# A change to a kernel

A Trainium2 kernel in raw Bass. Each change is traced through the code before it is run; then its result is given, and at the end why.

## The inputs

From the reference program:

~~~python
kernel_name = 'mk_adj_preln_d2_adj_r2_f0a128'
~~~

The reference program's inputs, by name, type and shape:

~~~text
x: float32 [3327, 256]
adj: float32 [3327, 3327]
L0_gnn_W1: float32 [256, 64]
L0_gnn_W2: float32 [64, 64]
L0_gnn_W3: float32 [256, 64]
L0_gnn_U1: float32 [2, 256, 256]
L0_gnn_U2: float32 [2, 256, 256]
L0_gnn_U3: float32 [2, 256, 256]
L0_gnn_gamma: float32 [256]
L0_gnn_beta: float32 [256]
L1_gnn_W_sa: float32 [256, 256]
L1_gnn_a_sa: float32 [1, 512]
L1_gnn_W_gcnb: float32 [256, 256]
L1_gnn_b_gcnb: float32 [256]
L1_gnn_Wa: float32 [1, 512]
L1_gnn_ba: float32 [1]
L1_gnn_Wb: float32 [1, 512]
L1_gnn_bb: float32 [1]
~~~

## The kernel

This version passes the check below. Parts that the changes do not touch are left out, as marked.

~~~python
from contextlib import ExitStack
import numpy as np
import concourse.bass as bass
from concourse import mybir
F32 = mybir.dt.float32
U8 = mybir.dt.uint8
I8 = mybir.dt.int8
I32 = mybir.dt.int32
ALU = mybir.AluOpType
ACT = mybir.ActivationFunctionType
AX = mybir.AxisListType.X
P = 128
N = 3327
NT = -(-N // P)
NP = NT * P
D = 256
DA = 64
W = D + 2
WH = D + 4
HALF = NT // 2
LC = 512
NL = -(-N // LC)
AC = -(-NT // 4)
PAIRS = NT // 2
P_NUC = 0.9
LN_EPS = 1e-5
CLIP = 1e-12
SIG_MIN = -87.0
FLOOR = (1.0 - P_NUC) * 0.999 / N
SPAN = 1.01 / FLOOR
COARSE = (3, 5)
HALVINGS = (7, 11)
MORE_ROUNDS = (1, 3)
EXACT_STEPS = 42
EXACT_ROUNDS = 4
FILL = ((8,) * 7, (4,) * 8)
ROW_MAX_AT = 1
TAKE = ((1,) * 10, (1,) * 11)
SLACK = 4e-6
def chunk_base(step):
    return (NT, NT + 8 * NT, NT + 18 * NT)[step]
def build(nc, x, adj_t, adj_n, w1t, w2, w3, u_all, wh, wg, rows, gate_bias, out):
    V = nc.vector
    with ExitStack() as ctx:
        def sb(name, shape, dt=F32):
            return ctx.enter_context(nc.sbuf_tensor(name, shape, dt))
        def ps(name, shape):
            return ctx.enter_context(nc.psum_tensor(name, shape, F32))
        def sem(name):
            return ctx.enter_context(nc.semaphore(name))
        xs = sb("xs", [P, NT * W])
        fb = sb("fb", [P, NT * 2 * D])
        xa = sb("xa", [P, NT * W])
        kq = [sb(f"kq{s}", [P, NP]) for s in range(2)]
        e_buf = [sb(f"e{i}", [P, NP]) for i in range(2)]
        a_buf = sb("a_buf", [P, NP])
        ring = sb("ring", [P, 2, HALF * P])
        tr = [sb(f"tr{i}", [P, 4 * P]) for i in range(2)]
        junk = sb("junk", [P, NP], U8)
        junk_act = sb("junk_act", [P, NP], I8)
        stage = sb("stage", [P, 6 * D])
        ident = sb("ident", [P, P])
        ones = sb("ones", [P, P])
        w_left = sb("w_left", [P, 2 * P])
        wqk = sb("wqk", [P, 2 * P])
        w1t_sb = sb("w1t_sb", [DA, D])
        w2_sb = sb("w2_sb", [DA, DA])
        q_st = [sb(f"q_st{i}", [DA, P]) for i in range(2)]
        neg_max = [sb(f"neg_max{i}", [P, 1]) for i in range(2)]
        z = [sb(f"z{i}", [P, 1]) for i in range(2)]
        inv_kept = [sb(f"inv_kept{i}", [P, 1]) for i in range(2)]
        inv_sum = sb("inv_sum", [P, 2])
        inv_sums = sb("inv_sums", [P, 2 * NT])
        tgt = sb("tgt", [P, 2])
        c_mid = [sb(f"c_mid{i}", [P, 1]) for i in range(2)]
        c_bias = sb("c_bias", [P, 1])
        c_off = sb("c_off", [P, 1])
        c_tgt = sb("c_tgt", [P, 1])
        c_relu = sb("c_relu", [P, 1])
        c_sign = sb("c_sign", [P, 1])
        c_sum = sb("c_sum", [P, 1])
        c_step = sb("c_step", [P, 1])
        lo = sb("lo", [P, 1])
# ... lines 84 to 124 left out
        bank_s = ps("bank_s", [P, LC])
# ... lines 126 to 143 left out
        q_in = [sem(f"q_in{i}") for i in range(2)]
        l_done = sem("l_done")
        l_copied = sem("l_copied")
        max_ready = sem("max_ready")
        coarse_ready = sem("coarse_ready")
        a_ready = sem("a_ready")
        xa_ready = sem("xa_ready")
        adj_in = [sem(f"adj_in{i}") for i in range(2)]
        adj_used = sem("adj_used")
        inv_ready = sem("inv_ready")
        s_ready = sem("s_ready")
        y_ready = sem("y_ready")
        staged = sem("staged")
        w_left_ready = sem("w_left_ready")
        sl_ready = sem("sl_ready")
        hh_ready = sem("hh_ready")
        full_in = [sem(f"full_in{i}") for i in range(2)]
        score_ready = sem("score_ready")
        score_exp = sem("score_exp")
# ... lines 163 to 173 left out
        def steps(eng, iteration):
            iteration(0, 0, True, False, True)
            with eng.Fori(0, PAIRS - 1) as pr:
                iteration(2 * pr + 1, 1, True, True, True)
                iteration(2 * pr + 2, 0, True, True, True)
            iteration(NT - 1, 1, True, True, False)
            iteration(NT, 0, False, True, False)
        @block.sync
        def _(sp):
            for u in range(2):
                sp.sem_inc(out_sent[u], 16)
            for from_one in (kq_ready, xa_ready, a_ready, y_ready, hh_ready, sl_ready, ts_ready):
                sp.sem_inc(from_one, 1)
            sp.dma_start(x1, x).then_inc(x_in, 16)
            sp.dma_start(w1t_sb[:, :], w1t).then_inc(w_in, 16)
            sp.dma_start(w2_sb[:, :], w2).then_inc(w_in, 16)
            for c in range(2):
                sp.dma_start(wqk[:, c * P:c * P + DA], w3[c * P:(c + 1) * P, :]).then_inc(wqk_in, 16)
            def load_q(step, k, par):
                sp.dma_start(q_st[par][:, :], kq[step][DA:P, bass.ds(k * P, P)]).then_inc(q_in[par], 16)
            def load_adj(src, k, half, piece):
                sp.wait_ge(adj_used, piece + 1)
                sp.dma_start(ring[:, half, :], src[bass.ds(2 * k + half, 1), :, :].rearrange(
                    "a p n -> (a p) n")).then_inc(adj_in[half], 16)
            def pieces(step, k):
                if step == 0:
                    for j, src in enumerate((adj_t, adj_t, adj_n, adj_n)):
                        load_adj(src, k, j % 2, 4 * k + j)
                else:
                    for half in range(2):
                        load_adj(adj_t, k, half, 4 * NT + 2 * k + half)
            for step in range(2):
                sp.wait_ge(kq_ready, 1 + (step + 1) * NT)
                load_q(step, 0, 0)
                load_q(step, 1, 1)
                if step == 1:
                    sp.wait_ge(l_done, NL * NT)
                    sp.dma_start(u_sb, u_all).then_inc(u_in, 16)
                with sp.Fori(0, PAIRS - 1) as pr:
                    for u in range(2):
                        sp.wait_ge(l_done, NL * (step * NT + 2 * pr + u + 1))
                        load_q(step, 2 * pr + u + 2, u)
                        pieces(step, 2 * pr + u)
                for u in range(2):
                    pieces(step, NT - 2 + u)
            sp.wait_ge(adj_used, 6 * NT + 2)
            sp.wait_ge(y_ready, 1 + NT)
            sp.dma_start(wh_sb, wh).then_inc(late_in, 16)
            sp.dma_start(wg_sb, wg).then_inc(late_in, 16)
            sp.dma_start(rows_sb, rows).then_inc(late_in, 16)
            sp.dma_start(gb_sb[:, :], gate_bias).then_inc(late_in, 16)
            sp.dma_start(x1, x).then_inc(x_in, 16)
            def load_full(k, par):
                for half in range(2):
                    sp.dma_start(e_buf[par][:, half * HALF * P:(half + 1) * HALF * P],
                                 adj_t[bass.ds(2 * k + half, 1), :, :].rearrange("a p n -> (a p) n")
                                 ).then_inc(full_in[par], 16)
            def store(k, par):
                sp.wait_ge(out_ready, k + 1)
                sp.dma_start(out[bass.ds(k * P, P), :], out_st[par]).then_inc(out_sent[par], 16)
# ... lines 234 to 237 left out
            with sp.Fori(0, PAIRS - 1) as pr:
                for u in range(2):
                    sp.wait_ge(et_ready, 2 * pr + u + 1)
                    sp.wait_ge(ts_done, 2 * pr + u + 1)
                    load_full(2 * pr + u + 2, u)
                    store(2 * pr + u, u)
            store(NT - 2, 0)
            sp.wait_ge(out_ready, NT)
            sp.dma_start(out[(NT - 1) * P:N, :], out_st[1][0:N - (NT - 1) * P, :]).then_inc(out_sent[1], 16)
            for u in range(2):
                sp.wait_ge(out_sent[u], 16 + 16 * PAIRS)
        @block.gpsimd
        def _(pool):
            nc.gpsimd.memset(ident[:, :], 0.0)
            nc.gpsimd.memset(ones[:, :], 1.0)
            nc.gpsimd.memset(flag[:, :], 0.0)
            for e in e_buf:
                nc.gpsimd.memset(e[:, N:NP], 0.0)
            for rows_with_ones in (xs, xa):
                cols = rows_with_ones[:, :].rearrange("p (k w) -> p k w", w=W)
                nc.gpsimd.memset(cols[:, :, D:W], 1.0)
            pool.drain()
            nc.gpsimd.affine_select(out=ident[:, :], in_=ident[:, :], compare_op=ALU.not_equal, fill=1.0,
                                    base=0, pattern=[[-1, P]], channel_multiplier=1)
            pool.drain().then_inc(const_ready, 1)
            pool.wait_ge(s_ready, NT)
            pool.wait_ge(xa_ready, 1 + NT)
            with pool.Fori(0, NT) as k:
                pool.wait_ge(tr_done, chunk_base(1) + 10 * k)
                nc.gpsimd.tensor_copy(stage[:, 0:2 * D], fb[:, bass.ds(k * 2 * D, 2 * D)])
                nc.gpsimd.tensor_copy(stage[:, 4 * D:5 * D], xa[:, bass.ds(k * W, D)])
                pool.drain().then_inc(staged, 1)
        @block.tensor
        def _(pe):
            mm = nc.tensor.matmul
            pe.sem_inc(adj_used, 2)
            pe.sem_inc(tr_used, 2)
            pe.sem_inc(att_done, 2)
            pe.wait_ge(const_ready, 1)
            pe.wait_ge(w_in, 32)
            for c in range(2):
                last = mm(bank_m[:, c * DA:(c + 1) * DA], w1t_sb[:, c * P:(c + 1) * P], w2_sb[:, :],
                          start=True, stop=True)
            last.then_inc(w12_done, 1)
            pe.wait_ge(w12_ready, 1)
            pe.wait_ge(wqk_in, 32)
            def transpose_blocks(bank, blocks):
                for b, source in enumerate(blocks):
                    last = nc.tensor.transpose(bank[:, b * P:(b + 1) * P], source, ident[:, :])
                last.then_inc(tr_done, 1)
            def transpose_chunk(g, par, blocks):
                pe.wait_ge(tr_ready, g + 1)
                transpose_blocks(bank_t[par], blocks)
            def use_chunk(g, par, products):
                pe.wait_ge(tr_ready, g + 3)
                for o, b, other, start, stop in products:
                    last = mm(o, tr[par][:, b * P:(b + 1) * P], other, start=start, stop=stop)
                last.then_inc(tr_used, 1)
            def two_blocks(rows):
                return rows[:, 0:P], rows[:, P:2 * P]
            def project_kq(g, par, m):
                pe.wait_ge(tr_ready, g + 3)
                pe.wait_ge(kq_ready, 1 + m)
                for c in range(2):
                    last = mm(bank_m[:, 0:P], wqk[:, c * P:(c + 1) * P], tr[par][:, c * P:(c + 1) * P],
                              start=(c == 0), stop=(c == 1))
                last.then_inc(tr_used, 1)
            def first_kq(k, par, begins, ends, ahead):
                if begins:
                    pe.wait_ge(h_ready, k + 1)
                    transpose_chunk(k, par, two_blocks(stage[:, (4 + par) * D:(5 + par) * D]))
                if ends:
                    project_kq(k - 1, 1 - par, k - 1)
            steps(pe, first_kq)
            def logits(step, k, par):
                n = step * NT + k
                pe.wait_ge(q_in[par], 16 * (step * PAIRS + k // 2 + 1))
                for c in range(NL):
                    width = min(LC, N - c * LC)
                    pe.wait_ge(l_copied, NL * n + c - 2 if c >= 3 else NL * n)
                    mm(bank_l[c % 3][:, 0:width], q_st[par][:, :], kq[step][0:DA, c * LC:c * LC + width],
                       start=True, stop=True).then_inc(l_done, 1)
            def s_product(step, k):
                pe.wait_ge(s_ready, step * NT + k)
                src, row, width = (xs, W, D + 1) if step == 0 else (fb, 2 * D, 2 * D)
                mm(bank_s[:, 0:width], ident[:, :], src[:, bass.ds(k * row, width)], start=True, stop=False)
                yield
                for half in range(2):
                    pe.wait_ge(adj_in[half], 16 * (2 * k + 1 if step == 0 else 2 * NT + k + 1))
                    for b in range(HALF):
                        j = half * HALF + b
                        last = mm(bank_s[:, 0:width], ring[:, half, b * P:(b + 1) * P],
                                  src[:, j * row:j * row + width], start=False, stop=(j == NT - 1))
                        if b == HALF - 1:
                            last.then_inc(adj_used, 1)
                        yield
                if step == 0:
                    sums = bank_s[:, D + 4:D + 4 + P]
                    mm(sums, ones[:, :], ident[:, :], start=True, stop=False)
                    yield
                    for half in range(2):
                        pe.wait_ge(adj_in[half], 16 * (2 * k + 2))
                        for b in range(HALF):
                            last = mm(sums, ones[:, :], ring[:, half, b * P:(b + 1) * P],
                                      start=False, stop=(half == 1 and b == HALF - 1))
                            if b == HALF - 1:
                                last.then_inc(adj_used, 1)
                            yield
            def some(work, n):
                for _ in range(n):
                    next(work, None)
            def a_product(step, k, between, n_between, logits_out):
                n = step * NT + k
                g = chunk_base(step) + (8 if step == 0 else 10) * k
                src = xs if step == 0 else xa
                pe.wait_ge(a_ready, 1 + n + 1)
                def product(c):
                    if c == 0:
                        pe.wait_ge(xa_ready, 1 + n)
                    use_chunk(g + c, c % 2, [(bank_xa[:, 0:D], j % 4, src[:, j * W:j * W + D],
                                              j == 0, j == NT - 1) for j in range(4 * c, min(4 * c + 4, NT))])
                def transpose_a(c):
                    transpose_blocks(chunk_bank[c], [a_buf[:, j * P:(j + 1) * P]
                                                     for j in range(4 * c, min(4 * c + 4, NT))])
# ... lines 362 to 378 left out
                def four_blocks(c):
                    return [stage[:, (4 * c + b) * P:(4 * c + b + 1) * P] for b in range(4)]
                def z_product(c):
                    use_chunk(g + 7 + c, (7 + c) % 2,
                              [(bank_m[:, 0:D], b, u_sb[:, (4 * c + b) * D:(4 * c + b + 1) * D],
                                c == 0 and b == 0, c == 2 and b == 3) for b in range(4)])
                pe.wait_ge(staged, k + 1)
                pe.wait_ge(s_ready, n + 1)
                pe.wait_ge(u_in, 16)
                pe.wait_ge(kq_ready, 1 + 2 * NT)
# ... lines 389 to 397 left out
            for step in range(2):
                def iteration(k, par, begins, ends, ahead):
                    between = s_product(step, k) if begins else iter(())
                    if ahead:
                        logits(step, k + 1, 1 - par)
                    if ends:
                        a_product(step, k - 1, between, FILL[step],
                                  NL * (step * NT + (k + 2 if ahead else NT)))
                    for _ in between:
                        pass
                logits(step, 0, 0)
                steps(pe, iteration)
            pe.wait_ge(late_in, 64)
            pe.wait_ge(w_left_ready, 1)
            def h_product(k, par, begins, ends, ahead):
                if begins:
                    pe.wait_ge(h_ready, NT + k + 1)
                    transpose_chunk(chunk_base(2) + k, par, two_blocks(stage[:, (4 + par) * D:(5 + par) * D]))
                if ends:
                    t = tr[1 - par]
                    pe.wait_ge(tr_ready, chunk_base(2) + k - 1 + 3)
# ... lines 419 to 422 left out
                    for c in range(2):
                        last = mm(bank_m[:, 0:P], w_left[:, c * P:(c + 1) * P], t[:, c * P:(c + 1) * P],
                                  start=(c == 0), stop=(c == 1))
                    last.then_inc(tr_used, 1)
            steps(pe, h_product)
            def layer(k, par):
# ... lines 429 to 431 left out
                for j in range(NT):
                    last = mm(bank_xa[:, 0:D], e_buf[par][:, j * P:(j + 1) * P], xs[:, j * W:j * W + D],
                              start=(j == 0), stop=(j == NT - 1))
                last.then_inc(ts_done, 1)
                pe.wait_ge(et_ready, k + 1)
                pe.wait_ge(comb_ready, k + 1)
                for j in range(NT):
                    last = mm(bank_l[par][:, 0:D + 1], kq[par][:, j * P:(j + 1) * P], hh[:, j * W:j * W + D + 1],
                              start=(j == 0), stop=(j == NT - 1))
                last.then_inc(att_done, 1)
                pe.wait_ge(ts_ready, 1 + k + 1)
                transpose_chunk(g, par, two_blocks(ts_st))
# ... lines 444 to 451 left out
        def _(act):
            def copy(dst, src, scale=1.0):
                return nc.scalar.activation(dst, src, ACT.Copy, scale=scale)
            act.sem_inc(tr_ready, 2)
            def copy_chunk(g, par, width, bank=None):
                act.wait_ge(tr_done, g + 1)
                act.wait_ge(tr_used, g + 1)
                copy(tr[par][:, 0:width], (bank or bank_t[par])[:, 0:width]).then_inc(tr_ready, 1)
            def root(count):
                act.wait_ge(stats_ready, count)
                nc.scalar.activation(std[:, :], std[:, :], ACT.Sqrt).then_inc(std_ready, 1)
                act.wait_ge(rstd_ready, count)
            def norm_relu(dst, k):
                return nc.scalar.activation(dst, x1[:, bass.ds(k * D, D)], ACT.Relu,
                                            bias=shift[:, bass.ds(k, 1)], scale=rstd[:, bass.ds(k, 1)])
            act.wait_ge(w12_done, 1)
            for c in range(2):
                last = copy(wqk[:, c * P + DA:(c + 1) * P], bank_m[:, c * DA:(c + 1) * DA])
            last.then_inc(w12_ready, 1)
            root(1)
            def first_kq(k, par, begins, ends, ahead):
                if begins:
                    act.wait_ge(tr_ready, k + 1)
                    norm_relu(stage[:, (4 + par) * D:(5 + par) * D], k).then_inc(h_ready, 1)
                if ends:
                    act.wait_ge(tr_used, k + 2)
                    copy(kq[0][:, bass.ds((k - 1) * P, P)], bank_m[:, 0:P]).then_inc(kq_ready, 1)
            steps(act, first_kq)
            def chunk_of(step, k):
                return chunk_base(step) + (8 if step == 0 else 10) * k
            def copy_logits(step, k, par):
                n = step * NT + k
                for c in range(NL):
                    width = min(LC, N - c * LC)
                    act.wait_ge(l_done, NL * n + c + 1)
                    if c == 0:
                        act.wait_ge(a_ready, n)
                    copy(e_buf[par][:, c * LC:c * LC + width], bank_l[c % 3][:, 0:width]).then_inc(l_copied, 1)
            def exps(step, k, par):
                act.drain()
                act.wait_ge(max_ready, step * NT + k + 1)
                nc.scalar.activation(e_buf[par][:, 0:N], e_buf[par][:, 0:N], ACT.Exp, bias=neg_max[par][:, :],
                                     accum_out=z[par][:, :])
                act.drain()
            def coarse_start(par):
                copy(c_tgt[:, :], z[par][:, :], -2.0 * P_NUC)
                copy(c_mid[par][:, :], z[par][:, :], FLOOR * SPAN ** 0.5)
            def coarse_sums(par):
                act.drain()
                copy(c_bias[:, :], c_mid[par][:, :], -2.0)
                nc.scalar.activation(c_off[:, :], c_mid[par][:, :], ACT.Identity, scale=float(N), bias=c_tgt[:, :])
                act.drain()
                nc.scalar.activation(junk_act[:, 0:N], e_buf[par][:, 0:N], ACT.Relu, scale=2.0, bias=c_bias[:, :],
                                     accum_out=c_relu[:, :])
            def coarse_count(par):
                act.drain()
                nc.scalar.activation(junk_act[:, 0:N], e_buf[par][:, 0:N], ACT.Sign, scale=2.0, bias=c_bias[:, :],
                                     accum_out=c_sign[:, :])
            def coarse_move(par, level, last):
                act.drain()
                nc.scalar.activation(c_sum[:, :], c_sign[:, :], ACT.Identity, scale=c_mid[par][:, :],
# ... lines 513 to 519 left out
                moved = copy(c_mid[par][:, :], c_mid[par][:, :], c_step[:, :])
                if last:
                    moved.then_inc(coarse_ready, 1)
            def ahead_parts(step, k, par):
                parts = [lambda: (exps(step, k, par), coarse_start(par))]
                for level in range(COARSE[step]):
                    parts += [lambda: coarse_sums(par),
                              lambda level=level: (coarse_count(par),
                                                   coarse_move(par, level, level == COARSE[step] - 1))]
                return parts
            def out_of_s(step, k):
                act.wait_ge(inv_ready, step * NT + k + 1)
                act.wait_ge(adj_used, 4 * k + 6 if step == 0 else 4 * NT + 2 * k + 4)
                if step == 0:
                    copy(fb[:, bass.ds(k * 2 * D, D)], bank_s[:, 0:D], inv_sum[:, 0:1])
                    copy(fb[:, bass.ds(k * 2 * D + D, D)], bank_s[:, 0:D], inv_sum[:, 1:2]).then_inc(s_ready, 1)
                else:
                    copy(stage[:, 2 * D:3 * D], bank_s[:, 0:D], inv_sum[:, 0:1])
                    copy(stage[:, 3 * D:4 * D], bank_s[:, D:2 * D], inv_sum[:, 1:2]).then_inc(s_ready, 1)
            def end_parts(step, k, par):
                g = chunk_of(step, k)
                def xa_out():
                    act.wait_ge(tr_used, g + AC + 2)
                    if step == 0:
                        copy(xa[:, bass.ds(k * W, D)], bank_xa[:, 0:D], inv_kept[par][:, :])
                    copy(stage[:, 5 * D:6 * D], bank_xa[:, 0:D], inv_kept[par][:, :]).then_inc(xa_ready, 1)
                def kq_out():
                    act.wait_ge(tr_used, g + 10)
                    copy(kq[1][:, bass.ds(k * P, P)], bank_m[:, 0:P]).then_inc(kq_ready, 1)
                parts = [lambda c=c: copy_chunk(g + c, c % 2, P * min(4, NT - 4 * c), chunk_bank[c])
                         for c in range(AC)]
# ... lines 551 to 553 left out
            for step in range(2):
# ... lines 555 to 571 left out
                exps(step, 0, 0)
                copy(c_mid[0][:, :], z[0][:, :], FLOOR * SPAN ** 0.5).then_inc(coarse_ready, 1)
                steps(act, iteration)
            root(2)
            root(3)
            def h_product(k, par, begins, ends, ahead):
                if begins:
                    act.wait_ge(tr_ready, chunk_base(2) + k + 1)
                    norm_relu(stage[:, (4 + par) * D:(5 + par) * D], k).then_inc(h_ready, 1)
                if ends:
                    act.wait_ge(tr_used, chunk_base(2) + k + 2)
                    copy(hh[:, bass.ds((k - 1) * W, D)], bank_s[:, 0:D])
                    copy(hb[:, bass.ds(3 * (k - 1), 3)], bank_s[:, D:D + 3])
                    copy(slb[:, bass.ds((k - 1) * P, P)], bank_m[:, 0:P]).then_inc(hh_ready, 1)
            steps(act, h_product)
            act.drain().then_inc(sl_ready, 1)
            def score_exps(k):
                act.wait_ge(score_ready, k + 1)
                nc.scalar.activation(a_buf[:, :], a_buf[:, :], ACT.Exp).then_inc(score_exp, 1)
            def layer(k, par, begins, ends, ahead):
                if ahead:
                    score_exps(k + 1)
                if ends:
                    copy_chunk(chunk_base(2) + NT + k - 1, 1 - par, 2 * P)
                    act.wait_ge(gate_arg, k)
                    nc.scalar.activation(gate[:, 2:4], gate[:, 0:2], ACT.Exp, scale=-1.0).then_inc(gate_exp, 1)
                    act.wait_ge(comb_ready, k + 2)
                    nc.scalar.activation(work2, work2, ACT.Exp, scale=-1.0).then_inc(comb_exp, 1)
                if begins:
                    act.wait_ge(ts_done, k + 1)
                    copy(ts_st, bank_xa[:, 0:D]).then_inc(ts_ready, 1)
            score_exps(0)
            steps(act, layer)
        @block.vector
        def _(dve):
            dve.sem_inc(comb_ready, 2)
            dve.wait_ge(const_ready, 1)
            def pair_stats(src, pr):
                for u in range(2):
                    V.bn_stats(bst[u][:, :], src(2 * pr + u))
                dve.drain()
                for u in range(2):
                    V.bn_aggr(mv[:, 2 * u:2 * u + 2], bst[u][:, :])
                dve.drain()
                V.tensor_copy(mvs[:, bass.ds(4 * pr, 4)], mv[:, :])
            def copy_rows(first, h_first):
                with dve.Fori(0, PAIRS) as pr:
                    for u in range(2):
                        k = 2 * pr + u
                        dve.wait_ge(h_ready, h_first + k + 1)
                        V.tensor_copy(xs[:, bass.ds(k * W, D)], stage[:, (4 + u) * D:(5 + u) * D])
                        dve.wait_ge(tr_done, first + k + 1)
                        dve.wait_ge(tr_used, first + k + 1)
                        V.tensor_copy(tr[u][:, 0:2 * P], bank_t[u][:, 0:2 * P])
                        dve.drain().then_inc(tr_ready, 1)
            def norms(count):
                both = mvs[:, :].rearrange("p (k t) -> p k t", t=2)
                dve.drain()
                V.tensor_scalar(std[:, :], both[:, :, 1], LN_EPS, None, ALU.add).then_inc(stats_ready, 1)
                dve.wait_ge(std_ready, count)
                V.reciprocal(rstd[:, :], std[:, :])
                dve.drain()
                V.scalar_tensor_tensor(out=shift[:, :], in0=both[:, :, 0], scalar=-1.0, in1=rstd[:, :],
                                       op0=ALU.mult, op1=ALU.mult).then_inc(rstd_ready, 1)
            dve.wait_ge(x_in, 16)
            with dve.Fori(0, PAIRS) as pr:
# ... lines 638 to 640 left out
            def mass_above(e, bound):
                V.scalar_tensor_tensor(out=junk[:, 0:N], in0=e[:, 0:N], scalar=bound, in1=e[:, 0:N],
                                       op0=ALU.is_ge, op1=ALU.mult, accum_out=mass[:, :])
                dve.drain()
            def targets(par):
                V.tensor_scalar(tgt[:, 0:1], z[par][:, :], P_NUC, None, ALU.mult)
                V.tensor_scalar(tgt[:, 1:2], z[par][:, :], P_NUC, 1.0 - SLACK, ALU.mult, ALU.mult)
                V.tensor_copy(mid[:, :], c_mid[par][:, :])
                dve.drain()
            def search(par, levels, last):
                for i in levels:
                    mass_above(e_buf[par], mid[:, :])
                    ratio = SPAN ** (0.5 ** (i + 1 if i == last else i + 2))
                    down = 1.0 if i == last else 1.0 / ratio
                    V.tensor_scalar(inc[:, :], mass[:, :], tgt[:, 0:1], ratio - down, ALU.is_ge, ALU.mult)
                    dve.drain()
                    V.scalar_tensor_tensor(out=hi[:, :] if i == last else mid[:, :], in0=inc[:, :], scalar=down,
                                           in1=mid[:, :], op0=ALU.add, op1=ALU.mult)
                    dve.drain()
# ... lines 660 to 682 left out
            def more_candidates(par, rounds):
                with dve.Fori(0, rounds):
                    V.tensor_scalar(bad[:, 0:1], kept[:, :], tgt[:, 1:2], None, ALU.is_lt)
                    V.tensor_tensor(inc[:, :], tau[:, :], hi[:, :], ALU.subtract)
                    dve.drain()
                    V.scalar_tensor_tensor(out=hi[:, :], in0=inc[:, :], scalar=bad[:, 0:1], in1=hi[:, :],
                                           op0=ALU.mult, op1=ALU.add)
                    dve.drain()
                    threshold(par)
            def search_exactly(par):
                e = e_buf[par]
                V.tensor_scalar(lo[:, :], z[par][:, :], FLOOR, None, ALU.mult)
                V.memset(wid[:, :], 1.01)
                dve.drain()
                with dve.Fori(0, EXACT_STEPS):
                    V.tensor_scalar(wid[:, :], wid[:, :], 0.5, None, ALU.mult)
                    dve.drain()
                    V.tensor_tensor(mid[:, :], lo[:, :], wid[:, :], ALU.add)
                    dve.drain()
                    mass_above(e, mid[:, :])
                    V.scalar_tensor_tensor(out=inc[:, :], in0=mass[:, :], scalar=tgt[:, 0:1], in1=wid[:, :],
                                           op0=ALU.is_ge, op1=ALU.mult)
                    dve.drain()
                    V.tensor_tensor(lo[:, :], lo[:, :], inc[:, :], ALU.add)
                    dve.drain()
                V.scalar_tensor_tensor(out=hi[:, :], in0=lo[:, :], scalar=1.0 + 2.0 ** -22, in1=wid[:, :],
                                       op0=ALU.mult, op1=ALU.add)
                dve.drain()
                threshold(par)
                more_candidates(par, EXACT_ROUNDS)
            def drop_ties(par):
                tie = e_buf[par]
                V.tensor_scalar(junk[:, :], a_buf[:, :], tau[:, :], None, ALU.is_equal)
                V.reciprocal(inc[:, :], tau[:, :])
                V.tensor_tensor(mid[:, :], tgt[:, 0:1], kept[:, :], ALU.subtract)
                V.tensor_scalar(lo[:, :], tau[:, :], -1.0, None, ALU.mult)
                dve.drain()
                V.tensor_tensor_scan(tie[:, :], junk[:, :], junk[:, :], 0.0, ALU.add, ALU.max)
                V.scalar_tensor_tensor(out=mid[:, :], in0=mid[:, :], scalar=inc[:, :], in1=ones[:, 0:1],
                                       op0=ALU.mult, op1=ALU.add)
                dve.drain()
                V.tensor_tensor(mid[:, :], mid[:, :], tie[:, NP - 1:NP], ALU.add)
                dve.drain()
                V.scalar_tensor_tensor(out=tie[:, :], in0=tie[:, :], scalar=mid[:, :], in1=junk[:, :],
                                       op0=ALU.is_ge, op1=ALU.mult)
                dve.drain()
                V.scalar_tensor_tensor(out=a_buf[:, :], in0=tie[:, :], scalar=lo[:, :], in1=a_buf[:, :],
                                       op0=ALU.mult, op1=ALU.add, accum_out=kept[:, :])
                dve.drain()
                V.memset(tie[:, N:NP], 0.0)
                dve.drain()
            def verdict():
                V.tensor_scalar(bad[:, 0:1], kept[:, :], tgt[:, 1:2], 100.0, ALU.is_lt, ALU.mult)
                V.tensor_scalar(bad[:, 1:2], kept[:, :], tau[:, :], tgt[:, 0:1], ALU.subtract, ALU.is_ge)
                dve.drain()
                V.tensor_tensor(flag[:, 0:1], bad[:, 0:1], bad[:, 1:2], ALU.add)
                dve.drain()
                V.transpose(flag_t[:, :], flag[:, :])
                dve.drain()
                V.tensor_reduce(flag_i[:, :], flag_t[:, :], AX, ALU.max)
                dve.drain()
                worst = [V.value_load(flag_i[32 * q:32 * q + 1, 0:1]) for q in range(4)]
                return worst[0] + worst[1] + worst[2] + worst[3]
            def mask(step, k, par):
                g = chunk_base(step) + (8 if step == 0 else 10) * k
                dve.wait_ge(tr_done, g - (1 if step == 0 else 3))
                threshold(par)
                first = verdict()
                with dve.If(first > 0):
                    with dve.If(first > 99):
                        more_candidates(par, MORE_ROUNDS[0])
                        second = verdict()
                        with dve.If(second > 99):
                            more_candidates(par, MORE_ROUNDS[1])
                            third = verdict()
                            with dve.If(third > 99):
                                search_exactly(par)
                    drop_ties(par)
                V.reciprocal(inv_kept[par][:, :], kept[:, :]).then_inc(a_ready, 1)
            def inverse_sums(step, k):
                dve.wait_ge(s_ready, step * NT + k)
                if step == 0:
                    dve.wait_ge(adj_used, 4 * k + 6)
                    V.tensor_copy(inv_sum[:, 0:1], bank_s[:, D:D + 1])
                    V.scalar_tensor_tensor(out=junk[:, 0:P], in0=bank_s[:, D + 4:D + 4 + P], scalar=1.0,
                                           in1=ident[:, :], op0=ALU.mult, op1=ALU.mult,
                                           accum_out=inv_sum[:, 1:2])
                    dve.drain()
                    V.tensor_scalar(inv_sum[:, :], inv_sum[:, :], CLIP, None, ALU.max)
                    dve.drain()
                    V.reciprocal(inv_sum[:, :], inv_sum[:, :]).then_inc(inv_ready, 1)
                    dve.drain()
                    V.tensor_copy(inv_sums[:, bass.ds(2 * k, 2)], inv_sum[:, :])
                else:
                    V.tensor_copy(inv_sum[:, :], inv_sums[:, bass.ds(2 * k, 2)]).then_inc(inv_ready, 1)
            def row_max(step, k, par):
                dve.wait_ge(l_copied, NL * (step * NT + k) + NL)
                V.tensor_reduce(neg_max[par][:, :], e_buf[par][:, 0:N], AX, ALU.max,
                                negate=True).then_inc(max_ready, 1)
            for step in range(2):
                def iteration(k, par, begins, ends, ahead):
                    if ends and not begins:
                        inverse_sums(step, k - 1)
                    if begins:
                        last = HALVINGS[step] - 1
                        first = COARSE[step] if ends else 0
                        dve.wait_ge(coarse_ready, step * NT + k + 1)
                        targets(par)
                        search(par, range(first, first + ROW_MAX_AT), last)
                        if ends:
                            inverse_sums(step, k - 1)
                        if ahead:
                            row_max(step, k + 1, 1 - par)
                        search(par, range(first + ROW_MAX_AT, last + 1), last)
                        mask(step, k, par)
                    if ends and step == 1:
                        dve.wait_ge(tr_used, chunk_base(1) + 10 * (k - 1) + 12)
                        y = xs[:, bass.ds((k - 1) * W, D)]
                        V.tensor_tensor(y, bank_m[:, 0:D], y, ALU.add).then_inc(y_ready, 1)
                row_max(step, 0, 0)
                steps(dve, iteration)
            dve.drain()
            with dve.Fori(0, PAIRS) as pr:
                pair_stats(lambda k: xs[:, bass.ds(k * W, D)], pr)
            norms(2)
            dve.wait_ge(x_in, 32)
            dve.wait_ge(late_in, 64)
            for c in range(2):
                w_sa = wh_sb[:, c * WH:c * WH + D]
                for i, (a, w) in enumerate(((a_left, work), (a_right, work2))):
                    dve.drain()
                    V.scalar_tensor_tensor(out=w, in0=w_sa, scalar=-1.0, in1=a, op0=ALU.mult, op1=ALU.mult,
# ... lines 815 to 839 left out
            def scores(k):
                grid = a_buf[:, :].rearrange("p (j c) -> p j c", c=P)
                V.tensor_tensor(grid, slb[:, bass.ds(k * P, P)].unsqueeze(1).to_broadcast([P, NT, P]),
                                n_sr.unsqueeze(2).to_broadcast([P, NT, P]), ALU.add)
                dve.drain()
                V.scalar_tensor_tensor(out=a_buf[:, :], in0=a_buf[:, :], scalar=0.01, in1=a_buf[:, :],
                                       op0=ALU.mult, op1=ALU.min).then_inc(score_ready, 1)
            def masked(k, par):
                dve.wait_ge(score_exp, k + 1)
                dve.wait_ge(full_in[par], 32 * (k // 2 + 1))
                dve.wait_ge(att_done, k + 1)
                V.scalar_tensor_tensor(out=kq[par][:, :], in0=e_buf[par][:, :], scalar=0.0, in1=a_buf[:, :],
                                       op0=ALU.not_equal, op1=ALU.mult).then_inc(et_ready, 1)
            def combine(k, par):
                att, gcn = bank_l[par], bank_l[2]
# ... lines 855 to 862 left out
                dve.drain()
                V.tensor_scalar(gate[:, 0:2], gate[:, 0:2], SIG_MIN, None, ALU.max).then_inc(gate_arg, 1)
                dve.wait_ge(gate_exp, k + 1)
                V.tensor_scalar(gate[:, 2:4], gate[:, 2:4], 1.0, None, ALU.add)
# ... lines 867 to 874 left out
                dve.drain()
                V.tensor_scalar(work2, work2, SIG_MIN, None, ALU.max).then_inc(comb_ready, 1)
                dve.wait_ge(comb_exp, k + 1)
                V.tensor_scalar(work2, work2, 1.0, None, ALU.add)
# ... lines 879 to 881 left out
                dve.wait_ge(out_sent[par], 16 + 16 * (k // 2))
                V.tensor_tensor(out_st[par], work2, x1[:, bass.ds(k * D, D)], ALU.add).then_inc(out_ready, 1)
            def layer(k, par, begins, ends, ahead):
                if begins:
                    masked(k, par)
                dve.drain()
                if ahead:
                    scores(k + 1)
                if ends:
                    combine(k - 1, 1 - par)
            dve.wait_ge(sl_ready, 2)
            scores(0)
            steps(dve, layer)
INPUTS = ("x", "adj_t", "adj_n", "w1t", "w2", "w3", "u_all", "wh", "wg", "rows", "gate_bias")
def kernel(**inputs):
    import concourse.bacc as bacc
    from concourse.bass_utils import run_bass_kernel_spmd
    a = {k: np.asarray(v) for k, v in inputs.items()}
    f32 = np.float32
    x = np.zeros((NP, D), f32)
    x[:N] = a["x"]
    adj = np.zeros((NP, NP), f32)
    adj[:N, :N] = a["adj"]
    blocks = adj.reshape(NT, P, NT, P)
    def halves(b):
        return np.ascontiguousarray(b.reshape(NT, P, 2, HALF * P).transpose(0, 2, 1, 3)).reshape(
            2 * NT, P, HALF * P)
    def by_feature(w):
        return np.ascontiguousarray(w.reshape(2, P, -1).transpose(1, 0, 2)).reshape(P, -1)
    u = [a["L0_gnn_U1"][0], a["L0_gnn_U2"][0], a["L0_gnn_U1"][1], a["L0_gnn_U2"][1],
         a["L0_gnn_U3"][0], a["L0_gnn_U3"][1]]
    wa, wb = a["L1_gnn_Wa"][0], a["L1_gnn_Wb"][0]
    rows = np.concatenate([a["L0_gnn_gamma"], a["L0_gnn_beta"], a["L1_gnn_a_sa"][0], a["L1_gnn_b_gcnb"]])
    gate_bias = np.concatenate([a["L1_gnn_ba"], a["L1_gnn_bb"]])
    arrays = {
        "x": np.ascontiguousarray(x.reshape(NT, P, D).transpose(1, 0, 2)).reshape(P, NT * D),
        "adj_t": halves(blocks.transpose(0, 3, 2, 1)),
        "adj_n": halves(blocks.transpose(2, 1, 0, 3)),
        "w1t": np.ascontiguousarray(a["L0_gnn_W1"].T),
        "w2": a["L0_gnn_W2"],
        "w3": a["L0_gnn_W3"],
        "u_all": np.concatenate([by_feature(w) for w in u], axis=1),
        "wh": by_feature(np.concatenate([a["L1_gnn_W_sa"], wa[D:, None], wb[D:, None],
                                             np.zeros((D, WH - D - 2), f32)], axis=1)),
        "wg": by_feature(np.concatenate([a["L1_gnn_W_gcnb"], wa[:D, None], wb[:D, None]], axis=1)),
        "rows": np.ascontiguousarray(np.broadcast_to(rows, (P, rows.size))),
        "gate_bias": np.ascontiguousarray(np.broadcast_to(gate_bias, (P, 2))),
    }
    nc = bacc.Bacc("TRN2", target_bir_lowering=False, num_devices=1)
    args, fed = [], {}
    for name in INPUTS:
        fed[f"in_{name}"] = np.ascontiguousarray(arrays[name])
        args.append(nc.dram_tensor(f"in_{name}", arrays[name].shape, F32, kind="ExternalInput").ap())
    out = nc.dram_tensor("out", (N, D), F32, kind="ExternalOutput").ap()
    build(nc, *args, out)
    r = run_bass_kernel_spmd(nc, [fed], core_ids=[0])
    return r.results[0]["out"]
~~~

## The check

Each version is built for the chip and then run in the instruction-level simulator with its race detector on. The run must end, and the outputs must be finite and agree with the reference within bounds. A version can fail by a data race, a semaphore race, a deadlock, NaN or inf, wrong values, a read of memory that it has not written, or a refusal by the build. The simulator fills memory that was never written with NaN and refuses most reads of bytes that still belong to an earlier tile.

## Change 1, to the kernel above

~~~diff
--- before.py
+++ after.py
@@ -29,17 +29,17 @@
 FLOOR = (1.0 - P_NUC) * 0.999 / N
 SPAN = 1.01 / FLOOR
 COARSE = (3, 5)
-HALVINGS = (7, 11)
+HALVINGS = (8, 11)
 MORE_ROUNDS = (1, 3)
 EXACT_STEPS = 42
 EXACT_ROUNDS = 4
-FILL = ((8,) * 7, (4,) * 8)
+FILL = ((4,) * 7, (4,) * 8)
 ROW_MAX_AT = 1
 TAKE = ((1,) * 10, (1,) * 11)
 SLACK = 4e-6
 def chunk_base(step):
     return (NT, NT + 8 * NT, NT + 18 * NT)[step]
-def build(nc, x, adj_t, adj_n, w1t, w2, w3, u_all, wh, wg, rows, gate_bias, out):
+def build(nc, x, adj_t, w1t, w2, w3, u_all, wh, wg, rows, gate_bias, out):
     V = nc.vector
     with ExitStack() as ctx:
         def sb(name, shape, dt=F32):
@@ -71,6 +71,8 @@
         inv_kept = [sb(f"inv_kept{i}", [P, 1]) for i in range(2)]
         inv_sum = sb("inv_sum", [P, 2])
         inv_sums = sb("inv_sums", [P, 2 * NT])
+        col_sums = sb("col_sums", [P, NT])
+        col_part = sb("col_part", [P, NT])
         tgt = sb("tgt", [P, 2])
         c_mid = [sb(f"c_mid{i}", [P, 1]) for i in range(2)]
         c_bias = sb("c_bias", [P, 1])
@@ -150,6 +152,8 @@
         xa_ready = sem("xa_ready")
         adj_in = [sem(f"adj_in{i}") for i in range(2)]
         adj_used = sem("adj_used")
+        adj_added = sem("adj_added")
+        xb_ready = sem("xb_ready")
         inv_ready = sem("inv_ready")
         s_ready = sem("s_ready")
         y_ready = sem("y_ready")
@@ -191,32 +195,30 @@
                 sp.dma_start(wqk[:, c * P:c * P + DA], w3[c * P:(c + 1) * P, :]).then_inc(wqk_in, 16)
             def load_q(step, k, par):
                 sp.dma_start(q_st[par][:, :], kq[step][DA:P, bass.ds(k * P, P)]).then_inc(q_in[par], 16)
-            def load_adj(src, k, half, piece):
-                sp.wait_ge(adj_used, piece + 1)
-                sp.dma_start(ring[:, half, :], src[bass.ds(2 * k + half, 1), :, :].rearrange(
-                    "a p n -> (a p) n")).then_inc(adj_in[half], 16)
-            def pieces(step, k):
-                if step == 0:
-                    for j, src in enumerate((adj_t, adj_t, adj_n, adj_n)):
-                        load_adj(src, k, j % 2, 4 * k + j)
-                else:
-                    for half in range(2):
-                        load_adj(adj_t, k, half, 4 * NT + 2 * k + half)
+            def load_adj(step, k):
+                for half in range(2):
+                    piece = 2 * (step * NT + k) + half
+                    sp.wait_ge(adj_used, piece + 1)
+                    if step == 0:
+                        sp.wait_ge(adj_added, piece + 1)
+                    sp.dma_start(ring[:, half, :], adj_t[bass.ds(2 * k + half, 1), :, :].rearrange(
+                        "a p n -> (a p) n")).then_inc(adj_in[half], 16)
             for step in range(2):
                 sp.wait_ge(kq_ready, 1 + (step + 1) * NT)
                 load_q(step, 0, 0)
                 load_q(step, 1, 1)
                 if step == 1:
+                    sp.wait_ge(adj_added, 2 * NT + 2)
                     sp.wait_ge(l_done, NL * NT)
                     sp.dma_start(u_sb, u_all).then_inc(u_in, 16)
                 with sp.Fori(0, PAIRS - 1) as pr:
                     for u in range(2):
                         sp.wait_ge(l_done, NL * (step * NT + 2 * pr + u + 1))
                         load_q(step, 2 * pr + u + 2, u)
-                        pieces(step, 2 * pr + u)
+                        load_adj(step, 2 * pr + u)
                 for u in range(2):
-                    pieces(step, NT - 2 + u)
-            sp.wait_ge(adj_used, 6 * NT + 2)
+                    load_adj(step, NT - 2 + u)
+            sp.wait_ge(adj_used, 4 * NT + 2)
             sp.wait_ge(y_ready, 1 + NT)
             sp.dma_start(wh_sb, wh).then_inc(late_in, 16)
             sp.dma_start(wg_sb, wg).then_inc(late_in, 16)
@@ -251,6 +253,7 @@
             nc.gpsimd.memset(ident[:, :], 0.0)
             nc.gpsimd.memset(ones[:, :], 1.0)
             nc.gpsimd.memset(flag[:, :], 0.0)
+            nc.gpsimd.memset(col_sums[:, :], 1.0)
             for e in e_buf:
                 nc.gpsimd.memset(e[:, N:NP], 0.0)
             for rows_with_ones in (xs, xa):
@@ -260,7 +263,7 @@
             nc.gpsimd.affine_select(out=ident[:, :], in_=ident[:, :], compare_op=ALU.not_equal, fill=1.0,
                                     base=0, pattern=[[-1, P]], channel_multiplier=1)
             pool.drain().then_inc(const_ready, 1)
-            pool.wait_ge(s_ready, NT)
+            pool.wait_ge(xb_ready, 1)
             pool.wait_ge(xa_ready, 1 + NT)
             with pool.Fori(0, NT) as k:
                 pool.wait_ge(tr_done, chunk_base(1) + 10 * k)
@@ -323,7 +326,7 @@
                 mm(bank_s[:, 0:width], ident[:, :], src[:, bass.ds(k * row, width)], start=True, stop=False)
                 yield
                 for half in range(2):
-                    pe.wait_ge(adj_in[half], 16 * (2 * k + 1 if step == 0 else 2 * NT + k + 1))
+                    pe.wait_ge(adj_in[half], 16 * (step * NT + k + 1))
                     for b in range(HALF):
                         j = half * HALF + b
                         last = mm(bank_s[:, 0:width], ring[:, half, b * P:(b + 1) * P],
@@ -331,18 +334,6 @@
                         if b == HALF - 1:
                             last.then_inc(adj_used, 1)
                         yield
-                if step == 0:
-                    sums = bank_s[:, D + 4:D + 4 + P]
-                    mm(sums, ones[:, :], ident[:, :], start=True, stop=False)
-                    yield
-                    for half in range(2):
-                        pe.wait_ge(adj_in[half], 16 * (2 * k + 2))
-                        for b in range(HALF):
-                            last = mm(sums, ones[:, :], ring[:, half, b * P:(b + 1) * P],
-                                      start=False, stop=(half == 1 and b == HALF - 1))
-                            if b == HALF - 1:
-                                last.then_inc(adj_used, 1)
-                            yield
             def some(work, n):
                 for _ in range(n):
                     next(work, None)
@@ -406,6 +397,8 @@
                     for _ in between:
                         pass
                 logits(step, 0, 0)
+                if step == 1:
+                    pe.wait_ge(xb_ready, 1)
                 steps(pe, iteration)
             pe.wait_ge(late_in, 64)
             pe.wait_ge(w_left_ready, 1)
@@ -529,10 +522,10 @@
                 return parts
             def out_of_s(step, k):
                 act.wait_ge(inv_ready, step * NT + k + 1)
-                act.wait_ge(adj_used, 4 * k + 6 if step == 0 else 4 * NT + 2 * k + 4)
+                act.wait_ge(adj_used, 2 * (step * NT + k) + 4)
                 if step == 0:
                     copy(fb[:, bass.ds(k * 2 * D, D)], bank_s[:, 0:D], inv_sum[:, 0:1])
-                    copy(fb[:, bass.ds(k * 2 * D + D, D)], bank_s[:, 0:D], inv_sum[:, 1:2]).then_inc(s_ready, 1)
+                    copy(fb[:, bass.ds(k * 2 * D + D, D)], bank_s[:, 0:D]).then_inc(s_ready, 1)
                 else:
                     copy(stage[:, 2 * D:3 * D], bank_s[:, 0:D], inv_sum[:, 0:1])
                     copy(stage[:, 3 * D:4 * D], bank_s[:, D:2 * D], inv_sum[:, 1:2]).then_inc(s_ready, 1)
@@ -741,6 +734,8 @@
                 dve.drain()
                 V.tensor_reduce(flag_i[:, :], flag_t[:, :], AX, ALU.max)
                 dve.drain()
+                return last_verdict()
+            def last_verdict():
                 worst = [V.value_load(flag_i[32 * q:32 * q + 1, 0:1]) for q in range(4)]
                 return worst[0] + worst[1] + worst[2] + worst[3]
             def mask(step, k, par):
@@ -757,24 +752,41 @@
                             third = verdict()
                             with dve.If(third > 99):
                                 search_exactly(par)
-                    drop_ties(par)
+                                verdict()
+                    final = last_verdict()
+                    with dve.If(final > 0):
+                        drop_ties(par)
                 V.reciprocal(inv_kept[par][:, :], kept[:, :]).then_inc(a_ready, 1)
             def inverse_sums(step, k):
                 dve.wait_ge(s_ready, step * NT + k)
                 if step == 0:
-                    dve.wait_ge(adj_used, 4 * k + 6)
-                    V.tensor_copy(inv_sum[:, 0:1], bank_s[:, D:D + 1])
-                    V.scalar_tensor_tensor(out=junk[:, 0:P], in0=bank_s[:, D + 4:D + 4 + P], scalar=1.0,
-                                           in1=ident[:, :], op0=ALU.mult, op1=ALU.mult,
-                                           accum_out=inv_sum[:, 1:2])
-                    dve.drain()
-                    V.tensor_scalar(inv_sum[:, :], inv_sum[:, :], CLIP, None, ALU.max)
-                    dve.drain()
-                    V.reciprocal(inv_sum[:, :], inv_sum[:, :]).then_inc(inv_ready, 1)
-                    dve.drain()
-                    V.tensor_copy(inv_sums[:, bass.ds(2 * k, 2)], inv_sum[:, :])
+                    dve.wait_ge(adj_used, 2 * k + 4)
+                    V.tensor_scalar(inv_sum[:, 0:1], bank_s[:, D:D + 1], CLIP, None, ALU.max)
+                    dve.drain()
+                    V.reciprocal(inv_sum[:, 0:1], inv_sum[:, 0:1]).then_inc(inv_ready, 1)
+                    dve.drain()
+                    V.tensor_copy(inv_sums[:, bass.ds(2 * k, 1)], inv_sum[:, 0:1])
                 else:
                     V.tensor_copy(inv_sum[:, :], inv_sums[:, bass.ds(2 * k, 2)]).then_inc(inv_ready, 1)
+            def add_columns(k):
+                for half in range(2):
+                    part = col_part[:, half * HALF:(half + 1) * HALF]
+                    dve.wait_ge(adj_in[half], 16 * (k + 1))
+                    V.tensor_reduce(part, ring[:, half, :].rearrange("p (b n) -> p b n", n=P), AX,
+                                    ALU.add).then_inc(adj_added, 1)
+                dve.drain()
+                V.tensor_tensor(col_sums[:, :], col_sums[:, :], col_part[:, :], ALU.add)
+                dve.drain()
+            def scale_xb():
+                inv_col = inv_sums[:, :].rearrange("p (k t) -> p k t", t=2)[:, :, 1]
+                V.tensor_scalar(col_sums[:, :], col_sums[:, :], CLIP, None, ALU.max)
+                dve.drain()
+                V.reciprocal(inv_col, col_sums[:, :])
+                dve.drain()
+                dve.wait_ge(s_ready, NT)
+                xb = fb[:, :].rearrange("p (k t) -> p k t", t=2 * D)[:, :, D:2 * D]
+                V.tensor_tensor(xb, xb, inv_col.unsqueeze(2).to_broadcast([P, NT, D]),
+                                ALU.mult).then_inc(xb_ready, 1)
             def row_max(step, k, par):
                 dve.wait_ge(l_copied, NL * (step * NT + k) + NL)
                 V.tensor_reduce(neg_max[par][:, :], e_buf[par][:, 0:N], AX, ALU.max,
@@ -793,12 +805,16 @@
                             inverse_sums(step, k - 1)
                         if ahead:
                             row_max(step, k + 1, 1 - par)
+                        if step == 0:
+                            add_columns(k)
                         search(par, range(first + ROW_MAX_AT, last + 1), last)
                         mask(step, k, par)
                     if ends and step == 1:
                         dve.wait_ge(tr_used, chunk_base(1) + 10 * (k - 1) + 12)
                         y = xs[:, bass.ds((k - 1) * W, D)]
                         V.tensor_tensor(y, bank_m[:, 0:D], y, ALU.add).then_inc(y_ready, 1)
+                if step == 1:
+                    scale_xb()
                 row_max(step, 0, 0)
                 steps(dve, iteration)
             dve.drain()
@@ -892,7 +908,7 @@
             dve.wait_ge(sl_ready, 2)
             scores(0)
             steps(dve, layer)
-INPUTS = ("x", "adj_t", "adj_n", "w1t", "w2", "w3", "u_all", "wh", "wg", "rows", "gate_bias")
+INPUTS = ("x", "adj_t", "w1t", "w2", "w3", "u_all", "wh", "wg", "rows", "gate_bias")
 def kernel(**inputs):
     import concourse.bacc as bacc
     from concourse.bass_utils import run_bass_kernel_spmd
@@ -916,7 +932,6 @@
     arrays = {
         "x": np.ascontiguousarray(x.reshape(NT, P, D).transpose(1, 0, 2)).reshape(P, NT * D),
         "adj_t": halves(blocks.transpose(0, 3, 2, 1)),
-        "adj_n": halves(blocks.transpose(2, 1, 0, 3)),
         "w1t": np.ascontiguousarray(a["L0_gnn_W1"].T),
         "w2": a["L0_gnn_W2"],
         "w3": a["L0_gnn_W3"],
~~~

### Trace

1. Hunks in the diff's order. NT = 26, since 26·128 = 3328 ≥ 3327; HALF = 13, PAIRS = 13, NL = 7.
   - Constants: `HALVINGS[0]` 7→8 and `FILL[0]` 8s→4s; `adj_n` leaves the arguments of `build`.
   - SBUF: new `col_sums` and `col_part`, each [P, NT] fp32.
   - Semaphores: new `adj_added` and `xb_ready`.
   - SP: `load_adj(step, k)` replaces `pieces`. It waits on `adj_used` and, in step 0, on `adj_added`. Step 1 first waits for `adj_added` 2·NT+2. The last `adj_used` count becomes 4·NT+2.
   - Pool: memset of `col_sums` to 1.0; the `s_ready` wait becomes `xb_ready`.
   - PE: `adj_in` counts change; the column-sum matmuls into `bank_s[:, D+4:]` go; a wait on `xb_ready` precedes `steps(pe, iteration)` in step 1.
   - ACT: `out_of_s` waits for `adj_used` 2(step·NT+k)+4, and the second half of `fb` is copied unscaled.
   - DVE: `last_verdict` is split out, `drop_ties` sits under a second If, `inverse_sums` shrinks, and `add_columns` and `scale_xb` are added and called.
   - Host: `adj_n` leaves INPUTS and `arrays`.

2. `adj_used` counts. PE seeds it with `pe.sem_inc(adj_used, 2)`. Each `s_product` now gives one increment per half, two per k. Piece 0 waits for 1 and piece 1 for 2, both met by the seed. Piece 2 (k = 1, half 0) waits for 3, the end of piece 0, which used the same half of `ring`. The last piece is 2·51+1 = 103 and waits for 104 = 2+102, after piece 101 in its half. The closing wait 4·26+2 = 106 equals 2+104. `out_of_s` at step 0, k = 0 waits for 4 = 2+2; at step 1, k = 25 it waits for 2·51+4 = 106. The counts agree.

3. `adj_added` counts. Its wait is `sp.wait_ge(adj_added, piece + 1)` in step 0, written in the same form as the `adj_used` wait. Who raises it to 1 before piece 0? The only increment in the new text is in `add_columns`: `V.tensor_reduce(part, ring[:, half, :]...).then_inc(adj_added, 1)`. The seeds elsewhere are `pe.sem_inc(adj_used, 2)`, `pe.sem_inc(tr_used, 2)`, `pe.sem_inc(att_done, 2)`, `act.sem_inc(tr_ready, 2)`, `dve.sem_inc(comb_ready, 2)`, and SP's list `(kq_ready, xa_ready, a_ready, y_ready, hh_ready, sl_ready, ts_ready)` plus `out_sent`. `adj_added` is in none. Could an unseen line seed it? The name is first created by this diff and the left-out lines are untouched by it, so they cannot use it.

4. First trip by hand. SP passes `kq_ready`, issues `load_q(0, 0, 0)` and `load_q(0, 1, 1)`, enters the Fori, waits `l_done` ≥ 7, and issues `load_q(0, 2, 0)`. Then `load_adj(0, 0)`: `adj_used` is 2 ≥ 1, and `adj_added` is 0 against 1. SP stops before the first `ring` DMA.
   DVE in iteration 0 of step 0 can pass `targets`, the one search pass and `row_max(0, 1, 1)`, then calls `add_columns(0)`, which executes `dve.wait_ge(adj_in[0], 16)`. The only increments of `adj_in` are on the `ring` DMAs in `load_adj`. SP waits for DVE and DVE waits for SP. PE joins them in `s_product` at `pe.wait_ge(adj_in[half], 16 * (step * NT + k + 1))`, also 16.

5. Is there another way out, such as an engine reaching the increment without the load? `add_columns` has its wait in front of each reduce in the same DVE stream, so the reduce is not issued. The total confirms a lost seed: 26 calls give 52 increments, while SP's `wait_ge(adj_added, 2 * NT + 2)` asks for 54. The cycle stands on every schedule.

6. Remaining places, briefly. `col_sums` is written by Pool's memset before `const_ready`, and DVE waits `const_ready` at its start. `col_part` is written by both reduces, with a drain before its read. `ring` partition q, block b, entry p holds adj[k·128+p, b·128+q], so summing the innermost axis gives partial column sums by block; starting at 1.0 replaces the identity term. The mathematics is sound.

7. `inverse_sums`: `tensor_scalar` reads one PSUM column `bank_s[:, D:D+1]` and writes SBUF, legal for VectorE with one PSUM input. A drain comes before the in-place reciprocal. `bank_s` is not rewritten until PE sees `s_ready` ≥ k+1, which ACT raises after `inv_ready`, so the read is over.

8. `scale_xb`: `inv_sums` column 1 of each pair is written by the reciprocal and read after a drain. `fb` is complete after `s_ready` ≥ 26, and both its later readers wait for `xb_ready`: PE before `steps(pe, iteration)` in step 1 and Pool before its loop. DVE's last `inverse_sums(0, 25)` precedes it in program order, so `s_ready` 26 can arrive.

9. `mask`: after `search_exactly` a new `verdict()` refreshes `flag_i`, so `last_verdict` reads the newest value; otherwise `flag_i` still holds the verdict just taken. `FILL[0]` of seven 4s drains 28 steps, while `s_product` yields 1+26 = 27, and `for _ in between` takes any rest. `a_product` and `iteration` are partly left out, so the interleaving is not fully visible; it does not bear on step 4.

10. Space: the two new buffers add 208 bytes of payload. Buffers in lines 84 to 124 are left out, so no total can be formed, and nothing printed shows a refusal. Operands of the new instructions are SBUF fp32 tensors with plain strides or a broadcast, as `scores` already uses.

11. Weighing. The one fault found is the unseeded `adj_added`. It is met at the first adjacency load, before any new arithmetic gives a result and before any output is stored. The modified code that runs earlier is a memset ordered by `const_ready`. The debugging page of the Trainium skill names an unsatisfiable set of semaphore waits as a usual cause of a kernel-level hang, and this is one. The forecast is that the run never ends: SP waits for `adj_added` ≥ 1 while DVE and PE wait for `adj_in[0]` ≥ 16.

Verdict before the run: it deadlocks (chance of passing: 2 in 100).

### Result

The version deadlocked.

~~~text
DeadlockException: Deadlock detected!
simulate(): machine quiescent with 42 timeline(s) still parked — deadlock:
  core 0 I-2147: parked on SemWait { wait: SyncWait { sync_type: semaphore, id: 118, ant_name: Some("l_done"), wait_mode: sem_ge_reg, wait_value: None, wait_reg: Some("Activation_tmp_2144") }, receive_overhead_ns: 4 }
  core 0 I-3382: parked on SemWait { wait: SyncWait { sync_type: semaphore, id: 124, ant_name: Some("adj_in0"), wait_mode: sem_ge_imm, wait_value: Some(16), wait_reg: None }, receive_overhead_ns: 7 }
  core 0 I-361: parked on SemWait { wait: SyncWait { sync_type: semaphore, id: 128, ant_name: Some("xb_ready"), wait_mode: sem_ge_imm, wait_value: Some(1), wait_reg: None }, receive_overhead_ns: 8 }
  core 0 I-484: parked on SemWait { wait: SyncWait { sync_type: semaphore, id: 124, ant_name: Some("adj_in0"), wait_mode: sem_ge_imm, wait_value: Some(16), wait_reg: None }, receive_overhead_ns: 29 }
[cut]
~~~

## Trying a fix

Steps 3 to 5 found this fault: adj_added never gets its starting 2. The printed waits on adj_in0 for 16 (I-3382, I-484) and on xb_ready (I-361) follow from it. The message is cut before any adj_added wait. DVE, its only other incrementer, should seed it.

~~~diff
--- before.py
+++ after.py
@@ -599,4 +599,5 @@
         def _(dve):
             dve.sem_inc(comb_ready, 2)
+            dve.sem_inc(adj_added, 2)
             dve.wait_ge(const_ready, 1)
             def pair_stats(src, pr):
~~~

The seed admits pieces 0 and 1. Piece 2 then waits for 3, the first reduce of the same half, and 52 reduces plus 2 give the 54 that step 1 awaits. All increments come from DVE in order. The remaining risk is a fault that the deadlock hid: the nested last_verdict, the values from scale_xb, or an ordering in the left-out lines. The printed counts agree, so a pass is likely. Chance of passing: 85 in 100.

The patched version passed the check.

The run confirms that the 2 added to `adj_added` was what the kernel lacked; the patched version was not run on a chip. The patch cures the fault and gives up nothing: both halves of `ring` can still be loaded ahead. In the try, "its only other incrementer" is inexact, since the reduces in `add_columns` on DVE gave the only increments. The printed code shows no other count that lacks its seed.

## Why change 1 failed

A wait can be met only if enough increments can come before it. The rule, and the cycle that breaks it here, are read from the code. The earlier kernel had no `adj_added`; its `load_adj` waited only on `adj_used`, which PE seeds with 2. A chip would hang too: the Trainium skill's page on debugging hangs lists unsatisfiable semaphore waits as a cause.

The trace in hindsight. Step 3 found the missing seed, step 4 followed it to the cycle, and step 5 checked it by the count 52 against 54. The result bears out the `adj_in` waits at 16 that step 4 named. One sentence of step 10 is too wide: the new `tensor_scalar` in `inverse_sums` reads `bank_s`, which is PSUM, as step 7 says, so not every operand of the new instructions is in SBUF. The forecast does not rest on it. Step 9 left the interleaving in `a_product` and `iteration` open because those lines are partly left out. The patched version keeps that code and passed in the simulator, which settles nothing about a chip. Step 10 could form no space total; the failing version was built and ran, so no refusal came.

To carry over. When a change adds a semaphore that a loader waits on before filling a reused buffer, check that the first fills of the slots free at the start can pass: either the count is seeded for them, as `adj_used` is here, or their waits are left out or ask for no increment that only a later load makes possible. The later waits, the final one included, must count the seed if there is one and leave it out if there is none.
